# A change to a kernel

A Trainium2 kernel in Tile for eight cores. Each change is traced through the code before it is run; then its result is given, and at the end why.

## The inputs

From the reference program:

~~~python
kernel_name = 'mk_hybrid_d1_jaxref_r8_749510'
~~~

The reference program's inputs, by name, type and shape, before any split over the cores:

~~~text
L0_attn_a_h: bfloat16 [8, 512, 128]
L0_attn_a_Wl: bfloat16 [128, 128]
L0_attn_a_Wr: bfloat16 [128, 128]
L0_attn_a_att_l: bfloat16 [1, 16]
L0_attn_a_att_r: bfloat16 [1, 16]
L0_attn_a_Wf: bfloat16 [128, 128]
L0_attn_a_ln_gamma: bfloat16 [128]
L0_attn_a_ln_beta: bfloat16 [128]
L0_attn_b_Wq: bfloat16 [128, 128]
L0_attn_b_Wk: bfloat16 [128, 128]
L0_attn_b_Wv: bfloat16 [128, 128]
L0_attn_b_Wo: bfloat16 [128, 128]
L0_attn_b_bo: bfloat16 [128]
L0_ffn_router_w: bfloat16 [8, 128]
L0_ffn_w1: bfloat16 [8, 128, 512]
L0_ffn_w2: bfloat16 [8, 512, 128]
~~~

## The kernel

This version passes the check below.

~~~python
import numpy as np
import concourse.bass as bass
from concourse import mybir
F32 = mybir.dt.float32
BF16 = mybir.dt.bfloat16
U32 = mybir.dt.uint32
I32 = mybir.dt.int32
ACT = mybir.ActivationFunctionType
ALU = mybir.AluOpType
AX = mybir.AxisListType
P = 128
EPS = 1e-5
SHIFT, LO, TINY, BIG = 50.0, 1e-30, 1e-37, 1e30
BOUND = ((SHIFT + 81.0) / (128.0 * 8.0 ** -0.5)) ** 8
def input_shard_spec():
    return {"L0_attn_a_h": (("core_a", "core_b", "hbm"), None, None)}
def _consts():
    import ml_dtypes
    bf = ml_dtypes.bfloat16
    p = np.arange(P)
    ident = np.eye(P)
    upper = (p[:, None] < p[None, :]).astype(np.float32)
    incl = upper + ident
    ones = np.ones((P, P))
    block = (p[:, None] // 16 == p[None, :] // 16).astype(np.float32)
    rep16 = (p[:, None] == p[None, :] % 16).astype(np.float32)
    diag = (p[:, None] <= p[None, :]).astype(np.float32)
    off = (p[:, None] > p[None, :]).astype(np.float32)
    sel = (((p[:, None] // 8) % 4) == np.arange(4)[None, :]).astype(np.float32)
    thr = np.broadcast_to(1024.0 * np.arange(9)[None, :], (P, 9))
    iota = np.broadcast_to(np.arange(8.0)[None, :], (P, 8))
    a1 = np.concatenate([ident, block, ones, rep16], 1).astype(bf)
    head = (p[:, None] // 8 == p[None, :] // 8).astype(np.float32)
    a2 = np.concatenate([head, upper, incl, diag, off, -30000.0 * (1 - diag), -30000.0 * (1 - off)], 1).astype(bf)
    f = np.concatenate([sel, thr, iota, np.full((P, 1), EPS), np.ones((P, 1)), ident], 1).astype(np.float32)
    dim = 8
    inv = 1.0 / 10000.0 ** (np.arange(0, dim, 2, dtype=np.float32) / dim)
    fr = np.arange(512, dtype=np.float32)[:, None] * inv[None, :].astype(np.float32)
    emb = np.concatenate([fr, fr], -1)
    cos, sin = np.cos(emb).T, np.sin(emb).T
    sgn = np.where(np.arange(8) < 4, -1.0, 1.0)[:, None]
    cosT = np.tile(cos, (16, 1))
    sinT = np.tile(sin * sgn, (16, 1))
    sc = 8.0 ** -0.5
    cs = np.concatenate([cosT * sc, sinT * sc, cosT, sinT], 1).astype(bf)
    r, e = np.arange(64) // 8, np.arange(64) % 8
    base = np.stack([(e[:, None] < np.arange(8)) | ((e[:, None] == np.arange(8)) & (r[:, None] < k)) for k in range(8)])
    return a1, a2, f, cs, base.astype(np.float32)
def kernel(tc, ins, outs):
    nc = tc.nc
    out = outs[0]
    x_d = ins["L0_attn_a_h"]
    consts = _consts()
    a1_d, a2_d, f_d, cs_d, base_d = (nc.inline_tensor(v, name=f"c_{i}") for i, v in enumerate(consts))
    with (
        tc.sbuf_pool(name="cst", bufs=1) as cst,
        tc.sbuf_pool(name="wk", bufs=2) as wk,
        tc.sbuf_pool(name="hp", bufs=10) as hp,
        tc.psum_pool(name="pb", bufs=2) as pb,
        tc.psum_pool(name="py", bufs=2) as py,
        tc.psum_pool(name="ps", bufs=2) as ps,
    ):
        uid = [0]
        def nm(s):
            uid[0] += 1
            return f"{s}_{uid[0]}"
        def C(shape, dt, name):
            return cst.tile(shape, dt, name=nm(name))
        def B(shape, dt, name):
            return pb.tile(shape, dt, name=nm(name), tag="b")
        def Y(shape, dt, name):
            return py.tile(shape, dt, name=nm(name), tag="y")
        def S(shape, dt, name):
            return ps.tile(shape, dt, name=nm(name), tag="s")
        def load(eng, shape, src, name, dt=BF16):
            t = C(shape, dt, name)
            eng.dma_start(out=t[:], in_=src)
            return t
        nc.scalar.preload_act_table_set("natural_log_exp_and_others")
        x_sb = C([P, 4, P], BF16, "x_sb")
        nc.sync.dma_start(out=x_sb[:].rearrange("p (a b) d -> p a b d", b=2), in_=x_d[0].rearrange("(a p b) d -> p a b d", a=2, b=2))
        wr_raw = load(nc.scalar, [P, P], ins["L0_attn_a_Wr"][:, :], "wr_raw")
        ca = load(nc.sync, [P, 4 * P], a1_d[:, :], "ca")
        ident, block, ones, rep16 = (ca[:, i * P:(i + 1) * P] for i in range(4))
        att16 = load(nc.scalar, [16, 1], ins["L0_attn_a_att_r"][:, :].rearrange("o d -> d o"), "att16")
        wf_raw = load(nc.sync, [P, P], ins["L0_attn_a_Wf"][:, :], "wf_raw")
        cf = load(nc.sync, [P, consts[2].shape[1]], f_d[:, :], "cf", F32)
        sel4, thr, iota, one1 = cf[:, 0:4], cf[:, 4:13], cf[:, 13:21], cf[:, 22:23]
        identf = cf[:, 23:23 + P]
        epsc = C([P, 1], F32, "epsc")
        nc.vector.memset(epsc[:], EPS)
        rw_raw = load(nc.sync, [8, P], ins["L0_ffn_router_w"][:, :], "rw_raw")
        gam = load(nc.sync, [P, P], ins["L0_attn_a_ln_gamma"][:].unsqueeze(0).to_broadcast([P, P]), "gam")
        bet = load(nc.sync, [P, P], ins["L0_attn_a_ln_beta"][:].unsqueeze(0).to_broadcast([P, P]), "bet")
        wq_raw, wk_raw, wv_raw, wo_raw = (load(nc.sync, [P, P], ins["L0_attn_b_" + k][:, :], k) for k in ("Wq", "Wk", "Wv", "Wo"))
        ca2 = load(nc.sync, [P, 7 * P], a2_d[:, :], "ca2")
        w1 = C([P, 8, 512], BF16, "w1")
        w2 = C([P, 8, 4, P], BF16, "w2")
        for n, c in enumerate((0, 4)):
            nc.sync.dma_start(out=w1[:, c:c + 4], in_=ins["L0_ffn_w1"][c:c + 4].rearrange("e d f -> d e f"))
            nc.sync.dma_start(out=w2[:, c:c + 4], in_=ins["L0_ffn_w2"][c:c + 4].rearrange("e (p j) d -> p e j d", j=4))
        head, upper, incl = (ca2[:, i * P:(i + 1) * P] for i in range(3))
        masks, bars = ca2[:, 3 * P:5 * P], ca2[:, 5 * P:7 * P]
        cs = load(nc.sync, [P, 4, 512], cs_d[:, :].rearrange("p (a t) -> p a t", a=4), "cs")
        bo = load(nc.gpsimd, [P, P], ins["L0_attn_b_bo"][:].unsqueeze(0).to_broadcast([P, P]), "bo")
        pid = nc.gpsimd.partition_id()
        before = load(nc.gpsimd, [64, 8], base_d[bass.ds(pid, 1), :, :].rearrange("o p e -> (o p) e"), "before", F32)
        def H(t, a):
            return t[:, 2 * a:2 * a + 2]
        def stats(src, a0, n, mv, by_act=False):
            st = wk.tile([P, 4, 6], F32, name=nm("st"), tag="st")
            for t in range(n):
                nc.vector.bn_stats(st[:, t, :], src[:, a0 + t, :])
            for t in range(n):
                nc.vector.bn_aggr(mv[:, a0 + t, :], st[:, t, :])
            v = mv[:, a0:a0 + n, 1]
            if by_act:
                ln = wk.tile([P, n], F32, name=nm("ln"), tag="ln")
                nc.scalar.activation(ln[:], v, ACT.Ln, bias=epsc[:])
                return nc.scalar.activation(v, ln[:], ACT.Exp, scale=-0.5)
            w = wk.tile([P, n], F32, name=nm("nw_w"), tag="nw_w")
            a = wk.tile([P, n], F32, name=nm("nw_a"), tag="nw_a")
            r = wk.tile([P, n], F32, name=nm("nw_r"), tag="nw_r")
            nc.vector.tensor_scalar(w[:], v, EPS, -0.5, op0=ALU.add, op1=ALU.mult)
            nc.vector.tensor_scalar(r[:].bitcast(I32), w[:].bitcast(I32), -0.5, float(0x5F3759DF - 2**22 - 2**30), op0=ALU.mult, op1=ALU.add)
            for it in range(2):
                for t in range(n):
                    c = slice(t, t + 1)
                    nc.vector.scalar_tensor_tensor(a[:, c], r[:, c], r[:, c], w[:, c], op0=ALU.mult, op1=ALU.mult)
                for t in range(n):
                    c = slice(t, t + 1)
                    nc.vector.scalar_tensor_tensor(v[:, c] if it else r[:, c], a[:, c], 1.5, r[:, c], op0=ALU.add, op1=ALU.mult)
        def normalize(dst, src, mv, a0, n):
            for t in range(a0, a0 + n):
                last = nc.vector.tensor_scalar(dst[:, t, :], src[:, t, :], mv[:, t, 0:1], mv[:, t, 1:2], op0=ALU.subtract, op1=ALU.mult)
            return last
        def transposed(src, name):
            pt = S([P, P], BF16, "pt")
            nc.tensor.transpose(pt[:], src[:], ident)
            w = C([P, P], BF16, name)
            nc.scalar.copy(w[:], pt[:])
            return w
        mv0 = C([P, 4, 2], F32, "mv0")
        stats(x_sb, 0, 4, mv0, by_act=True)
        hn = C([P, 4, P], BF16, "hn")
        normalize(hn, x_sb, mv0, 0, 4)
        WrT = transposed(wr_raw, "WrT")
        attp = S([P, 1], F32, "attp")
        nc.tensor.matmul(attp[:], rep16[0:16, :], att16[:], start=True, stop=True)
        attf = C([P, 1], F32, "attf")
        nc.scalar.copy(attf[:], attp[:])
        Afull = C([P, P], BF16, "Afull")
        nc.scalar.activation(Afull[:], block, ACT.Copy, scale=attf[:, 0:1])
        gp = S([P, P], F32, "gp")
        nc.tensor.matmul(gp[:], wr_raw[:], Afull[:], start=True, stop=True)
        G01 = C([P, P], BF16, "G01")
        nc.scalar.activation(G01[:], gp[:], ACT.Copy, scale=0.01)
        WfT = transposed(wf_raw, "WfT")
        pt = Y([P, 512], BF16, "ptT")
        for t in range(4):
            nc.tensor.transpose(pt[:, t * P:(t + 1) * P], hn[:, t, :], ident)
        hnT = C([P, 512], BF16, "hnT")
        nc.vector.tensor_copy(hnT[:], pt[:])
        frT = Y([P, 512], F32, "frT")
        nc.tensor.matmul(frT[:], WrT[:], hnT[:], start=True, stop=True)
        lk = C([P, 512], BF16, "lk")
        nc.scalar.activation(lk[:], frT[:], ACT.Relu, scale=0.99)
        srT = S([P, 512], F32, "srT")
        nc.tensor.matmul(srT[:], G01[:], hnT[:], start=True, stop=False)
        scored = nc.tensor.matmul(srT[:], Afull[:], lk[:], start=False, stop=True)
        nmax = C([P, 1], F32, "nmax")
        nc.vector.tensor_reduce(nmax[:], srT[:], axis=AX.X, op=ALU.max, negate=True)
        pa = C([P, 512], F32, "pa")
        la = C([P, 1], F32, "la")
        nc.scalar.activation(pa[:], srT[:], ACT.Exp, bias=nmax[:], accum_out=la[:])
        scr = C([P, 512], F32, "scr")
        ctx = C([P, 1], F32, "ctx")
        nc.vector.scalar_tensor_tensor(scr[:], pa[:], 1.0, frT[:], op0=ALU.mult, op1=ALU.mult, accum_out=ctx[:])
        rl = C([P, 1], F32, "rl")
        nc.vector.reciprocal(rl[:], la[:])
        c32 = C([P, 1], F32, "c32")
        chi, clo = C([P, 1], BF16, "chi"), C([P, 1], BF16, "clo")
        nc.vector.tensor_scalar(c32[:], ctx[:], rl[:, 0:1], None, op0=ALU.mult)
        nc.vector.tensor_scalar(chi[:], ctx[:], rl[:, 0:1], None, op0=ALU.mult)
        nc.vector.tensor_tensor(clo[:], c32[:], chi[:], op=ALU.subtract)
        okp = C([P, 1], F32, "okp")
        def rotated(w):
            r = C([P, P], BF16, "rot")
            wv, rv = (t[:].rearrange("p (h u i) -> p h u i", u=2, i=4) for t in (w, r))
            nc.gpsimd.tensor_copy(rv[:, :, 0, :], wv[:, :, 1, :])
            nc.gpsimd.tensor_copy(rv[:, :, 1, :], wv[:, :, 0, :])
            return r
        ws = {}
        g, G = C([P, 2, P], F32, "g"), C([P, 2, P], BF16, "G")
        f = C([P, 2], F32, "f")
        def b_weights():
            for k, raw in (("q", wq_raw), ("ku", wk_raw), ("v", wv_raw), ("o", wo_raw)):
                ws[k] = transposed(raw, "w" + k)
            ws["qr"] = rotated(ws["q"])
            gp = S([P, 2, P], F32, "gp")
            for n, k in enumerate(("q", "ku")):
                nc.tensor.matmul(gp[:, n, :], ws[k][:], ws[k][:], start=True, stop=True)
            nc.scalar.copy(g[:], gp[:])
            nc.gpsimd.tensor_scalar(G[:], g[:], 1e4, -1e4, op0=ALU.min, op1=ALU.max)
            nc.gpsimd.tensor_tensor(G[:], G[:], head.unsqueeze(1).to_broadcast([P, 2, P]), op=ALU.mult)
        def b_norms():
            g2p = S([P, 2, P], F32, "g2p")
            for n in range(2):
                nc.tensor.matmul(g2p[:, n, :], G[:, n, :], G[:, n, :], start=True, stop=True)
            for n in range(2):
                nc.scalar.activation(g[:, n, :], g2p[:, n, :], ACT.Square, accum_out=f[:, n:n + 1])
        def b_bound():
            fb = C([P, 2], BF16, "fb")
            nc.gpsimd.tensor_copy(fb[:], f[:])
            fh_ = S([P, 2], F32, "fhead")
            nc.tensor.matmul(fh_[:], head, fb[:], start=True, stop=True)
            nc.scalar.copy(f[:], fh_[:])
            nc.gpsimd.tensor_scalar(okp[:], f[:, 0:1], f[:, 1:2], BOUND, op0=ALU.mult, op1=ALU.is_le)
        def b_key_weights():
            wk_ok = C([P, P], BF16, "wk_ok")
            nc.gpsimd.tensor_scalar(wk_ok[:], wk_raw[:], okp[:, 0:1], None, op0=ALU.mult)
            ws["k"] = transposed(wk_ok, "wk")
            ws["kr"] = rotated(ws["k"])
        with tc.issue_after(scored.ins):
            b_weights()
        fh = Y([P, P], F32, "fh")
        nc.tensor.matmul(fh[:], chi[:].to_broadcast([P, P]), WfT[:], start=True, stop=False)
        nc.tensor.matmul(fh[:], clo[:].to_broadcast([P, P]), WfT[:], start=False, stop=True)
        xb = C([P, 4, P], F32, "xb")
        nc.gpsimd.tensor_tensor(xb[:], x_sb[:], bet[:].unsqueeze(1).to_broadcast([P, 4, P]), op=ALU.add)
        y = C([P, 4, P], F32, "y")
        z = C([P, 4, P], F32, "z")
        x1 = C([P, 4, P], F32, "x1")
        mv1 = C([P, 4, 2], F32, "mv1")
        def attn_a_y(a):
            for t in (2 * a, 2 * a + 1):
                nc.vector.scalar_tensor_tensor(y[:, t, :], x_sb[:, t, :], mv0[:, t, 1:2], fh[:], op0=ALU.mult, op1=ALU.add)
        def attn_a_tail(a, by_act):
            stats(y, 2 * a, 2, mv1, by_act)
            for t in (2 * a, 2 * a + 1):
                nc.vector.scalar_tensor_tensor(z[:, t, :], y[:, t, :], mv1[:, t, 0:1], gam[:], op0=ALU.subtract, op1=ALU.mult)
            for t in (2 * a, 2 * a + 1):
                nc.vector.scalar_tensor_tensor(x1[:, t, :], z[:, t, :], mv1[:, t, 1:2], xb[:, t, :], op0=ALU.mult, op1=ALU.add)
        rsum = C([8, 1], F32, "rsum")
        rwc = C([8, P], F32, "rwc")
        rwT = C([P, 8], F32, "rwT")
        def router_weights():
            nc.vector.tensor_reduce(rsum[:], rw_raw[:], axis=AX.X, op=ALU.add)
            nc.vector.tensor_scalar(rsum[:], rsum[:], 1.0 / P, None, op0=ALU.mult)
            nc.vector.tensor_scalar(rwc[:], rw_raw[:], rsum[:, 0:1], None, op0=ALU.subtract)
            ptr = S([P, 8], F32, "ptr")
            nc.tensor.transpose(ptr[:], rwc[:], identf[0:8, 0:8])
            nc.vector.tensor_copy(rwT[:], ptr[:])
        def warm(n, after):
            w = B([P, 4, 256], F32, "warm")
            with tc.issue_after(after.ins):
                for i in range(n):
                    nc.tensor.matmul(w[:, i % 4, :], ident, ca[:, 0:256], start=True, stop=True)
        class Moe:
            def __init__(self, x_in, dst):
                self.x_in, self.dst = x_in, dst
                self.mv = C([P, 4, 2], F32, "mv")
                self.xn = C([P, 4, P], BF16, "xn")
                self.xTf = C([P, 4, P], F32, "xTf")
                self.xnT = C([P, 4, P], BF16, "xnT")
                self.top = C([P, 4, 8], F32, "top")
                self.idx = C([P, 4, 8], U32, "idx")
                self.mk = C([P, 4, 2, 8], BF16, "mk")
                self.M = C([P, 4, 8], BF16, "M")
                self.ybf = C([P, 2, 8, 2, P], BF16, "ybf")
                self.D = C([P, 4, 8, P], BF16, "D")
                self.cw = C([P, 4, 8], F32, "cw")
                self.cwb = C([P, 4, 8], BF16, "cwb")
                self.sum = C([P, 4, P], F32, "sum")
            def prep(self, a, by_act=False, fill=False):
                pf = S([P, 2, P], F32, "pf")
                for b in range(2):
                    t_ = nc.tensor.transpose(pf[:, b, :], self.x_in[:, 2 * a + b, :], identf)
                self.rstd = stats(self.x_in, 2 * a, 2, self.mv, by_act)
                if fill:
                    warm(8, t_)
                normalize(self.xn, self.x_in, self.mv, 2 * a, 2)
                pt = S([P, 2, P], BF16, "ptx")
                for b in range(2):
                    t_ = nc.tensor.transpose(pt[:, b, :], self.xn[:, 2 * a + b, :], ident)
                if fill:
                    warm(2, t_)
                nc.vector.tensor_copy(H(self.xnT, a), pt[:])
                nc.vector.tensor_copy(H(self.xTf, a), pf[:])
            def route(self, a):
                lg = S([P, 2, 8], F32, "lg")
                for b in range(2):
                    nc.tensor.matmul(lg[:, b, :], self.xTf[:, 2 * a + b, :], rwT[:], start=True, stop=True)
                for b in range(2):
                    nc.vector.max(self.top[:, 2 * a + b, :], lg[:, b, :])
                for b in range(2):
                    nc.vector.max_index(self.idx[:, 2 * a + b, :], self.top[:, 2 * a + b, :], lg[:, b, :])
                mk = H(self.mk, a)
                nc.vector.tensor_tensor(mk, H(self.idx, a)[:, :, 0:2].unsqueeze(3).to_broadcast([P, 2, 2, 8]),
                                        iota.unsqueeze(1).unsqueeze(1).to_broadcast([P, 2, 2, 8]), op=ALU.is_equal)
                nc.vector.tensor_tensor(H(self.M, a), mk[:, :, 0, :], mk[:, :, 1, :], op=ALU.add)
            def counts(self, ok=None):
                n = P + (2 if ok is not None else 0)
                M = self.M
                cp = S([8, n], F32, "cp")
                for t in range(4):
                    nc.tensor.matmul(cp[:, 0:P], M[:, t, :], ones, start=t == 0, stop=t == 3, skip_group_check=True)
                if ok is not None:
                    nc.tensor.matmul(cp[:, P:n], ones[:, 0:8], ok, start=True, stop=True, skip_group_check=True)
                cnt = C([8, n], F32, "cnt")
                nc.vector.tensor_copy(cnt[:], cp[:])
                allc = C([64, n], F32, "allc")
                with tc.collective(replica_groups=[list(range(8))], shared_outs=[allc[:]], sems=1) as cc:
                    (recv,) = cc.sems
                    inc = cc.remote_dma_broadcast_einops(allc[:], cnt[:], remote_sem=recv, repeat="R p f -> S (R p) f")
                    cc.wait_inc(recv, inc, acquire=[allc[:]])
                rk = S([P, 2, 2, 8], F32, "rk")
                Mv = M[:].rearrange("p (a b) e -> p a b e", b=2)
                def mm(o, l, r, **kw):
                    nc.tensor.matmul(o, l, r, skip_group_check=True, **kw)
                mm(rk[:], upper, Mv[:, :, 1:2, :].to_broadcast([P, 2, 2, 8]), start=True, stop=False)
                mm(rk[:, :, 0, :], upper, Mv[:, :, 0, :], start=False, stop=False)
                mm(rk[:, :, 1, :], incl, Mv[:, :, 0, :], start=False, stop=False)
                for b in range(2):
                    mm(rk[:, 1, :, :], ones, Mv[:, 0, b:b + 1, :].to_broadcast([P, 2, 8]), start=False, stop=False)
                top, wt = self.top, C([P, 4, 2], F32, "wt")
                nc.vector.tensor_tensor(wt[:, :, 0], top[:, :, 0], top[:, :, 1], op=ALU.subtract)
                nc.vector.tensor_tensor(wt[:, :, 0], wt[:, :, 0], self.mv[:, :, 1], op=ALU.mult)
                nc.scalar.activation(wt[:, :, 0], wt[:, :, 0], ACT.Tanh, scale=0.5)
                nc.vector.tensor_scalar(wt[:, :, 1], wt[:, :, 0], -0.5, 0.5, op0=ALU.mult, op1=ALU.add)
                nc.vector.tensor_scalar(wt[:, :, 0], wt[:, :, 0], 0.5, 0.5, op0=ALU.mult, op1=ALU.add)
                mm(rk[:], allc[:, 0:P], before[:].unsqueeze(1).unsqueeze(1).to_broadcast([64, 2, 2, 8]), start=False, stop=True)
                rk4 = rk[:].rearrange("p a b e -> p (a b) e")
                mkr = C([P, 4, 2, 8], F32, "mkr")
                nc.vector.tensor_tensor(mkr[:], self.mk[:], rk4.unsqueeze(2).to_broadcast([P, 4, 2, 8]), op=ALU.mult)
                pos = C([P, 8], F32, "pos")
                nc.vector.tensor_reduce(pos[:], mkr[:].rearrange("p t k e -> p (t k) e"), axis=AX.X, op=ALU.add)
                ge = C([P, 8, 9], F32, "ge")
                nc.vector.tensor_tensor(ge[:], pos[:].unsqueeze(2).to_broadcast([P, 8, 9]), thr.unsqueeze(1).to_broadcast([P, 8, 9]), op=ALU.is_ge)
                oh = C([P, 8, 8], F32, "oh")
                nc.vector.tensor_tensor(oh[:], ge[:, :, 0:8], ge[:, :, 1:9], op=ALU.subtract)
                nc.vector.tensor_tensor(oh[:], oh[:], wt[:].rearrange("p t k -> p (t k)").unsqueeze(2).to_broadcast([P, 8, 8]), op=ALU.mult)
                ohv = oh[:].rearrange("p (t k) c -> p t k c", k=2)
                nc.vector.tensor_tensor(self.cw[:], ohv[:, :, 0, :], ohv[:, :, 1, :], op=ALU.add)
                nc.vector.tensor_copy(self.cwb[:], self.cw[:])
                return allc
            def up(self, a, c):
                hps = B([P, 4, 256], F32, "hps")
                for j in range(4):
                    nc.tensor.matmul(hps[:, j, :], w1[:, c, j::4], H(self.xnT, a).rearrange("p b q -> p (b q)"), start=True, stop=True)
                ht = hp.tile([P, 4, 2, P], BF16, name=nm("ht"), tag="ht")
                self.last = nc.scalar.activation(ht[:].rearrange("p j b q -> p (j b q)"), hps[:].rearrange("p j q -> p (j q)"), ACT.Gelu)
                return ht
            def down(self, a, c, ht, keep, pool):
                if c >= keep:
                    yp = Y([P, 2, P], F32, "yd")
                else:
                    if c % 2 == 0:
                        self.yp = Y([P, 2, 2, P], F32, "yp")
                    yp = self.yp[:, c % 2]
                for b in range(2):
                    for j in range(4):
                        nc.tensor.matmul(yp[:, b, :], ht[:, j, b, :], w2[:, c, j, :], start=j == 0, stop=j == 3)
                d, s = H(self.dst, a), H(self.sum, a)
                if c >= keep:
                    for b in range(2):
                        nc.vector.scalar_tensor_tensor(d[:, b, :] if c == 7 else s[:, b, :], yp[:, b, :], self.cw[:, 2 * a + b, c:c + 1],
                                                       s[:, b, :], op0=ALU.mult, op1=ALU.add)
                elif c % 2:
                    nc.scalar.copy(self.ybf[:, a, c - 1:c + 1], self.yp[:])
                if c == keep - 1:
                    self.gather(a, keep, d if keep == 8 else s, pool)
            def gather(self, a, n, d, pool):
                D = H(self.D, a)
                for b, lo, hi, eng in pool:
                    eng.tensor_tensor(D[:, b, lo:hi], ident.unsqueeze(1).to_broadcast([P, hi - lo, P]),
                                      self.cwb[:, 2 * a + b, lo:hi].unsqueeze(2).to_broadcast([P, hi - lo, P]), op=ALU.mult)
                acc = S([P, 2, P], F32, "acc")
                for b in range(2):
                    for c in range(n):
                        nc.tensor.matmul(acc[:, b, :], D[:, b, c, :], self.ybf[:, a, c, b, :], start=c == 0, stop=c == n - 1)
                nc.vector.tensor_tensor(d, acc[:], H(self.x_in, a), op=ALU.add)
            def work(self, a, keep, pool):
                return [(lambda c=c: self.up(a, c), lambda ht, c=c: self.down(a, c, ht, keep, pool)) for c in range(8)]
        x2 = C([P, 4, P], F32, "x2")
        xq = C([P, 4, P], BF16, "xq")
        xqT = C([P, 512], BF16, "xqT")
        qk = C([P, 2, 512], BF16, "qk")
        k4 = C([P, 4, 512], BF16, "k4")
        va = C([P, 4, 16, 9], BF16, "va")
        nc.gpsimd.memset(va[:], 1.0)
        shift = C([P, 1], F32, "shift")
        nc.gpsimd.memset(shift[:], -SHIFT)
        tiny = C([1, P], BF16, "tiny")
        nc.gpsimd.memset(tiny[:], TINY)
        sums = C([1, 32, 9], BF16, "sums")
        nc.gpsimd.memset(sums[:], 0.0)
        nc.gpsimd.memset(sums[:, :, 8], 1.0)
        x2b = C([P, 4, P], F32, "x2b")
        mv2 = C([P, 4, 2], F32, "mv2")
        okb = C([P, 2], F32, "okb")
        okh = C([P, 2], BF16, "okh")
        ready = [None]
        def b_qk(a, wk_, wkr_):
            sl = slice(256 * a, 256 * a + 256)
            pa_ = S([P, 2, 256], F32, "qk_a")
            nc.tensor.matmul(pa_[:, 0, :], ws["q"][:], xqT[:, sl], start=True, stop=True)
            nc.tensor.matmul(pa_[:, 1, :], wk_[:], xqT[:, sl], start=True, stop=True)
            t1 = wk.tile([P, 2, 256], BF16, name=nm("t1"), tag="t1")
            nc.vector.tensor_tensor(t1[:], pa_[:], cs[:, 0:4:2, sl], op=ALU.mult)
            pr_ = S([P, 2, 256], F32, "qk_r")
            nc.tensor.matmul(pr_[:, 0, :], ws["qr"][:], xqT[:, sl], start=True, stop=True)
            nc.tensor.matmul(pr_[:, 1, :], wkr_[:], xqT[:, sl], start=True, stop=True)
            t2 = wk.tile([P, 2, 256], BF16, name=nm("t2"), tag="t2")
            nc.vector.tensor_tensor(t2[:], pr_[:], cs[:, 1:4:2, sl], op=ALU.mult)
            nc.vector.tensor_tensor(qk[:, :, sl], t1[:], t2[:], op=ALU.add)
            for i in range(4):
                ready[0] = nc.vector.tensor_scalar(k4[:, i, sl], qk[:, 1, sl], sel4[:, i:i + 1], None, op0=ALU.mult)
        def b_prep(a, by_act=False):
            stats(x2, 2 * a, 2, mv2, by_act)
            normalize(xq, x2, mv2, 2 * a, 2)
            nc.gpsimd.tensor_tensor(H(x2b, a), H(x2, a), bo[:].unsqueeze(1).to_broadcast([P, 2, P]), op=ALU.add)
            pt = S([P, 2, P], BF16, "ptq")
            for b in range(2):
                nc.tensor.transpose(pt[:, b, :], xq[:, 2 * a + b, :], ident)
            sl = slice(256 * a, 256 * a + 256)
            nc.vector.tensor_copy(xqT[:, sl].rearrange("p (q b) -> p b q", b=2), pt[:])
            b_qk(a, ws["k"], ws["kr"])
            vp = S([P, 2, P], F32, "vp")
            for n in range(2):
                nc.tensor.matmul(vp[:, n, :], xqT[:, (2 * a + n) * P:(2 * a + n + 1) * P], ws["v"][:], start=True, stop=True)
            nc.vector.tensor_copy(va[:, 2 * a:2 * a + 2, :, 0:8], vp[:].rearrange("p n (h d) -> p n h d", d=8))
        def new_op():
            op = Y([P, 2, 16, 9], F32, "op")
            nc.tensor.matmul(op[:].rearrange("p n h d -> p (n h d)"), tiny[:], sums[:].rearrange("o h d -> o (h d)"), start=True, stop=False, skip_group_check=True)
            return op
        def b_attend(a, on_pe):
            op = new_op()
            blocks = [(0, 0, 256), (1, 128, 128)] if a == 0 else [(1, 256, 128), (2, 256, 256), (3, 384, 128)]
            units = []
            for j, q0, nq in blocks:
                per = 512 // nq
                banks = [(j, q0, nq, g, range(i, i + per)) for i in range(0, 4, per) for g in range(4)]
                units += [banks[n:n + 2] for n in range(0, len(banks), 2)]
            last = [None]
            def scores(u):
                sp = B([P, 2, 512], F32, "sp")
                j, q0, nq = u[0][:3]
                m0 = q0 - j * P
                barred = units.index(u) in on_pe
                if barred:
                    for b in range(2):
                        nc.tensor.matmul(sp[:, b, :], ident, bars[:, m0:m0 + nq].unsqueeze(1).to_broadcast([P, 512 // nq, nq]),
                                         start=True, stop=False, skip_group_check=True)
                for n in range(len(u[0][4])):
                    for b, (j, q0, nq, g, hs) in enumerate(u):
                        gs = slice(32 * g, 32 * g + 32)
                        nc.tensor.matmul(sp[:, b, n * nq:(n + 1) * nq], k4[gs, hs[n], j * P:(j + 1) * P], qk[gs, 0, q0:q0 + nq],
                                         start=not barred, stop=True, tile_position=(32 * g, 0), skip_group_check=barred)
                pr = hp.tile([P, 2, 512], BF16, name=nm("pr"), tag="ht")
                last[0] = nc.scalar.activation(pr[:].rearrange("p a q -> p (a q)"), sp[:].rearrange("p a q -> p (a q)"), ACT.Exp, bias=shift[:])
                if barred:
                    return pr
                prv = pr[:].rearrange("p a (n q) -> p (a n) q", q=nq)
                with tc.issue_after(ready[0].ins):
                    nc.vector.tensor_tensor(prv, prv, masks[:, m0:m0 + nq].unsqueeze(1).to_broadcast([P, 1024 // nq, nq]), op=ALU.mult)
                return pr
            def values(u, pr):
                for b, (j, q0, nq, g, hs) in enumerate(u):
                    for n, i in enumerate(hs):
                        for q in range(0, nq, P):
                            qb = (q0 + q) // P - 2 * a
                            h = 4 * g + i
                            nc.tensor.matmul(op[:, qb, h, :], pr[:, b, n * nq + q:n * nq + q + P], va[:, j, h, :],
                                             start=False, stop=True, skip_group_check=True)
            stream([(lambda u=u: scores(u), lambda pr, u=u: values(u, pr)) for u in units])
            return op, last[0]
        def b_attend_safe(a):
            op = new_op()
            neg = C([P, 2, P], F32, "neg")
            nc.vector.tensor_scalar(neg[:, 0, :], upper, BIG, -BIG, op0=ALU.mult, op1=ALU.add)
            nc.vector.tensor_scalar(neg[:, 1, :], upper, -BIG, None, op0=ALU.mult)
            for qb in (2 * a, 2 * a + 1):
                k0 = 1 if qb == 0 else 0
                blocks = range(k0, 2)
                for g in range(4):
                    gs = slice(32 * g, 32 * g + 32)
                    sp = B([P, 4, 2, P], F32, "sps")
                    for i in range(4):
                        nc.tensor.matmul(sp[:, i, k0:2, :], qk[gs, 0, qb * P:(qb + 1) * P], k4[gs, i, (qb - 1 + k0) * P:(qb + 1) * P],
                                         start=True, stop=True, tile_position=(32 * g, 0))
                    sm = wk.tile([P, 4, 2, P], F32, name=nm("sm"), tag="sm")
                    nc.vector.tensor_tensor(sm[:, :, k0:2, :], sp[:, :, k0:2, :], neg[:, k0:2, :].unsqueeze(1).to_broadcast([P, 4, 2 - k0, P]), op=ALU.add)
                    mx = wk.tile([P, 4], F32, name=nm("mx"), tag="mx")
                    nc.vector.tensor_reduce(mx[:], sm[:, :, k0:2, :], axis=AX.XY, op=ALU.max, negate=True)
                    pr = hp.tile([P, 4, 2, P], BF16, name=nm("prs"), tag="ht")
                    pt = S([P, 4, 2, P], BF16, "pts")
                    for i in range(4):
                        nc.scalar.activation(pr[:, i, k0:2, :], sm[:, i, k0:2, :], ACT.Exp, bias=mx[:, i:i + 1])
                        for kb in blocks:
                            nc.tensor.transpose(pt[:, i, kb, :], pr[:, i, kb, :], ident)
                    pk = hp.tile([P, 4, 2, P], BF16, name=nm("pks"), tag="ht")
                    nc.vector.tensor_copy(pk[:, :, k0:2, :], pt[:, :, k0:2, :])
                    for i in range(4):
                        for kb in blocks:
                            h = 4 * g + i
                            nc.tensor.matmul(op[:, qb - 2 * a, h, :], pk[:, i, kb, :], va[:, qb - 1 + kb, h, :],
                                             start=False, stop=True, skip_group_check=True)
            return op
        def b_out(a, op, x3, watch):
            rl2 = wk.tile([P, 2, 16], F32, name=nm("rl2"), tag="rl2")
            nc.vector.reciprocal(rl2[:], op[:, :, :, 8])
            ob = wk.tile([P, 2, P], BF16, name=nm("ob"), tag="ob")
            nc.vector.tensor_tensor(ob[:].rearrange("p n (h d) -> p n h d", d=8), op[:, :, :, 0:8], rl2[:].unsqueeze(3).to_broadcast([P, 2, 16, 8]), op=ALU.mult)
            if watch:
                t = wk.tile([P, 2, 16], F32, name=nm("okt"), tag="okt")
                nc.vector.scalar_tensor_tensor(t[:], op[:, :, :, 8], LO, ones[:, 0:32].rearrange("p (n h) -> p n h", n=2), op0=ALU.is_ge, op1=ALU.mult,
                                               accum_out=okb[:, a:a + 1])
                nc.vector.tensor_tensor(okh[:, a:a + 1], okb[:, a:a + 1], okp[:], op=ALU.mult)
            pt = S([P, 2, P], BF16, "pto")
            for n in range(2):
                nc.tensor.transpose(pt[:, n, :], ob[:, n, :], ident)
            obT = wk.tile([P, 256], BF16, name=nm("obT"), tag="obT")
            nc.vector.tensor_copy(obT[:], pt[:].rearrange("p n q -> p (n q)"))
            pp = S([P, 2, P], F32, "pp")
            for b in range(2):
                nc.tensor.matmul(pp[:, b, :], obT[:, b::2], ws["o"][:], start=True, stop=True)
            nc.vector.tensor_tensor(H(x3, a), pp[:], H(x2b, a), op=ALU.add)
        def stream(work, lag=2):
            held = []
            for first, second in work:
                held.append((second, first()))
                if len(held) > lag:
                    f, r = held.pop(0)
                    f(r)
            for f, r in held:
                f(r)
        def store(x4, a):
            every = C([P, 8, 256], BF16, "every")
            with tc.collective(replica_groups=[list(range(8))], shared_outs=[every[:]], sems=1) as cc:
                (recv,) = cc.sems
                inc = cc.remote_dma_broadcast_einops(every[:], H(x4, a).rearrange("p t d -> p (t d)"), remote_sem=recv, repeat="R p f -> S p R f")
                cc.wait_inc(recv, inc, acquire=[every[:]])
            ov = out[:, :, :].rearrange("r (a p b) d -> a p r (b d)", a=2, b=2)[a]
            nc.sync.dma_start(out=ov[:, 0:4], in_=every[:, 0:4, :])
            nc.scalar.dma_start(out=ov[:, 4:8], in_=every[:, 4:8, :])
        m1 = Moe(x1, x2)
        router_weights()
        attn_a_y(0)
        attn_a_tail(0, True)
        m1.prep(0, True, True)
        with tc.issue_after(m1.rstd.ins):
            nc.scalar.preload_act_table_set("gelu_and_others")
            b_norms()
            attn_a_y(1)
            attn_a_tail(1, False)
            m1.prep(1)
            m1.route(0)
            m1.route(1)
            m1.counts()
            b_bound()
            b_key_weights()
            first = ((0, 0, 8, nc.vector), (1, 0, 6, nc.gpsimd), (1, 6, 8, nc.vector))
            stream(m1.work(0, 8, first))
            b_prep(0)
            stream(m1.work(1, 6, ((0, 0, 6, nc.gpsimd), (1, 0, 6, nc.gpsimd))), 1)
        with tc.issue_after(m1.last.ins):
            nc.scalar.preload_act_table_set("natural_log_exp_and_others")
            b_prep(1)
        x3 = C([P, 4, P], F32, "x3")
        x4 = C([P, 4, P], BF16, "x4")
        m2 = Moe(x3, x4)
        with tc.issue_after(m1.last.ins):
            op0, _ = b_attend(0, (0, 1, 2, 3, 4, 5))
            b_out(0, op0, x3, True)
            m2.prep(0, True)
            m2.rstd0 = m2.rstd
            m2.route(0)
            op1, last = b_attend(1, ())
        b_out(1, op1, x3, True)
        m2.prep(1)
        m2.route(1)
        with tc.issue_after(last.ins), tc.issue_after(m2.rstd0.ins):
            nc.scalar.preload_act_table_set("gelu_and_others")
            allc = m2.counts(okh[:])
            fp = S([1, 2], F32, "fp")
            nc.tensor.matmul(fp[:], one1[0:64, :], allc[:, P:P + 2], start=True, stop=True)
            fs = C([1, 1], F32, "fs")
            fl = C([1, 1], I32, "fl")
            nc.vector.tensor_reduce(fs[:], fp[:], axis=AX.X, op=ALU.add)
            nc.vector.tensor_scalar(fl[:], fs[:], 2.0 * 64 * 32 * P - 0.5, None, op0=ALU.is_lt)
            flag = nc.values_load(fl[0:1, 0:1], min_val=0, max_val=1)
            stream(m2.work(0, 8, first))
            store(x4, 0)
            stream(m2.work(1, 6, ((0, 0, 6, nc.vector), (1, 0, 6, nc.gpsimd))), 1)
            store(x4, 1)
        with tc.If(flag > 0):
            x3s = C([P, 4, P], F32, "x3s")
            x4s = C([P, 4, P], BF16, "x4s")
            m3 = Moe(x3s, x4s)
            kur = rotated(ws["ku"])
            for a in range(2):
                b_qk(a, ws["ku"], kur)
                b_out(a, b_attend_safe(a), x3s, False)
                m3.prep(a)
                m3.route(a)
            m3.counts()
            for a in range(2):
                stream(m3.work(a, 8, first))
                store(x4s, a)
~~~

## The check

Each version is built for the chip and then run in the instruction-level simulator with its race detector on. The run must end, and the outputs must be finite and agree with the reference within bounds. A version can fail by a data race, a semaphore race, a deadlock, NaN or inf, wrong values, a read of memory that it has not written, or a refusal by the build. The simulator fills memory that was never written with NaN and refuses most reads of bytes that still belong to an earlier tile. Tile gives a tile its slot at its first write; tiles of one tag take their slots in the order in which the code first writes them, while other ready work may be reordered; a deadlock over slots is found when the kernel is built. The race detector takes semaphore waits and drains, with what follows from them, as order. Queue order serves between TensorE's matmuls and transposes, except in the row-tile case below; on another engine it does not order a compute instruction's write after an earlier compute instruction's read, whatever the distance. It also counts as data races, when nothing orders them, two engines on one PSUM bank and 32-partition quadrant, reads included; two matmuls from different row tiles of one tiling mode into one bank and quadrant; and two Pool instructions in which different Q7 cores both read or both write the same 16 partitions, the cores being counted from each operand's start partition. A wait on an engine's compute instruction covers its earlier compute instructions. Most reads of SBUF or PSUM bytes last written under another tensor's name are refused, padding included.

## Change 1, to the kernel above

~~~diff
--- before.py
+++ after.py
@@ -183,23 +183,28 @@
         nc.vector.tensor_scalar(c32[:], ctx[:], rl[:, 0:1], None, op0=ALU.mult)
         nc.vector.tensor_scalar(chi[:], ctx[:], rl[:, 0:1], None, op0=ALU.mult)
         nc.vector.tensor_tensor(clo[:], c32[:], chi[:], op=ALU.subtract)
-        okp = C([P, 1], F32, "okp")
+        okp, selok = C([P, 1], F32, "okp"), C([P, 4], F32, "selok")
         def rotated(w):
             r = C([P, P], BF16, "rot")
-            wv, rv = (t[:].rearrange("p (h u i) -> p h u i", u=2, i=4) for t in (w, r))
+            wv, rv = (t.rearrange("p (h u i) -> p h u i", u=2, i=4) for t in (w, r[:]))
             nc.gpsimd.tensor_copy(rv[:, :, 0, :], wv[:, :, 1, :])
             nc.gpsimd.tensor_copy(rv[:, :, 1, :], wv[:, :, 0, :])
-            return r
+            return r[:]
         ws = {}
         g, G = C([P, 2, P], F32, "g"), C([P, 2, P], BF16, "G")
         f = C([P, 2], F32, "f")
         def b_weights():
-            for k, raw in (("q", wq_raw), ("ku", wk_raw), ("v", wv_raw), ("o", wo_raw)):
-                ws[k] = transposed(raw, "w" + k)
-            ws["qr"] = rotated(ws["q"])
+            pt = S([P, 4, P], BF16, "ptw")
+            wT = C([P, 4, P], BF16, "wT")
+            for n, (k, raw) in enumerate((("q", wq_raw), ("k", wk_raw), ("v", wv_raw), ("o", wo_raw))):
+                nc.tensor.transpose(pt[:, n, :], raw[:], ident)
+                ws[k] = wT[:, n, :]
+            nc.scalar.copy(wT[:], pt[:])
+            for k in "qk":
+                ws[k + "r"] = rotated(ws[k])
             gp = S([P, 2, P], F32, "gp")
-            for n, k in enumerate(("q", "ku")):
-                nc.tensor.matmul(gp[:, n, :], ws[k][:], ws[k][:], start=True, stop=True)
+            for n, k in enumerate(("q", "k")):
+                nc.tensor.matmul(gp[:, n, :], ws[k], ws[k], start=True, stop=True)
             nc.scalar.copy(g[:], gp[:])
             nc.gpsimd.tensor_scalar(G[:], g[:], 1e4, -1e4, op0=ALU.min, op1=ALU.max)
             nc.gpsimd.tensor_tensor(G[:], G[:], head.unsqueeze(1).to_broadcast([P, 2, P]), op=ALU.mult)
@@ -216,11 +221,7 @@
             nc.tensor.matmul(fh_[:], head, fb[:], start=True, stop=True)
             nc.scalar.copy(f[:], fh_[:])
             nc.gpsimd.tensor_scalar(okp[:], f[:, 0:1], f[:, 1:2], BOUND, op0=ALU.mult, op1=ALU.is_le)
-        def b_key_weights():
-            wk_ok = C([P, P], BF16, "wk_ok")
-            nc.gpsimd.tensor_scalar(wk_ok[:], wk_raw[:], okp[:, 0:1], None, op0=ALU.mult)
-            ws["k"] = transposed(wk_ok, "wk")
-            ws["kr"] = rotated(ws["k"])
+            nc.gpsimd.tensor_scalar(selok[:], sel4, okp[:, 0:1], None, op0=ALU.mult)
         with tc.issue_after(scored.ins):
             b_weights()
         fh = Y([P, P], F32, "fh")
@@ -272,13 +273,15 @@
                 self.cw = C([P, 4, 8], F32, "cw")
                 self.cwb = C([P, 4, 8], BF16, "cwb")
                 self.sum = C([P, 4, P], F32, "sum")
-            def prep(self, a, by_act=False, fill=False):
+            def lead(self, a, by_act=False, fill=False):
                 pf = S([P, 2, P], F32, "pf")
                 for b in range(2):
                     t_ = nc.tensor.transpose(pf[:, b, :], self.x_in[:, 2 * a + b, :], identf)
-                self.rstd = stats(self.x_in, 2 * a, 2, self.mv, by_act)
+                (nc.scalar.copy if by_act else nc.vector.tensor_copy)(H(self.xTf, a), pf[:])
                 if fill:
                     warm(8, t_)
+            def prep(self, a, by_act=False, fill=False):
+                self.rstd = stats(self.x_in, 2 * a, 2, self.mv, by_act)
                 normalize(self.xn, self.x_in, self.mv, 2 * a, 2)
                 pt = S([P, 2, P], BF16, "ptx")
                 for b in range(2):
@@ -286,7 +289,6 @@
                 if fill:
                     warm(2, t_)
                 nc.vector.tensor_copy(H(self.xnT, a), pt[:])
-                nc.vector.tensor_copy(H(self.xTf, a), pf[:])
             def route(self, a):
                 lg = S([P, 2, 8], F32, "lg")
                 for b in range(2):
@@ -323,6 +325,12 @@
                 mm(rk[:, :, 1, :], incl, Mv[:, :, 0, :], start=False, stop=False)
                 for b in range(2):
                     mm(rk[:, 1, :, :], ones, Mv[:, 0, b:b + 1, :].to_broadcast([P, 2, 8]), start=False, stop=False)
+                self.slots = allc, rk
+                return allc
+            def weights(self):
+                allc, rk = self.slots
+                def mm(o, l, r, **kw):
+                    nc.tensor.matmul(o, l, r, skip_group_check=True, **kw)
                 top, wt = self.top, C([P, 4, 2], F32, "wt")
                 nc.vector.tensor_tensor(wt[:, :, 0], top[:, :, 0], top[:, :, 1], op=ALU.subtract)
                 nc.vector.tensor_tensor(wt[:, :, 0], wt[:, :, 0], self.mv[:, :, 1], op=ALU.mult)
@@ -343,7 +351,6 @@
                 ohv = oh[:].rearrange("p (t k) c -> p t k c", k=2)
                 nc.vector.tensor_tensor(self.cw[:], ohv[:, :, 0, :], ohv[:, :, 1, :], op=ALU.add)
                 nc.vector.tensor_copy(self.cwb[:], self.cw[:])
-                return allc
             def up(self, a, c):
                 hps = B([P, 4, 256], F32, "hps")
                 for j in range(4):
@@ -401,21 +408,21 @@
         okb = C([P, 2], F32, "okb")
         okh = C([P, 2], BF16, "okh")
         ready = [None]
-        def b_qk(a, wk_, wkr_):
+        def b_qk(a, sel):
             sl = slice(256 * a, 256 * a + 256)
             pa_ = S([P, 2, 256], F32, "qk_a")
-            nc.tensor.matmul(pa_[:, 0, :], ws["q"][:], xqT[:, sl], start=True, stop=True)
-            nc.tensor.matmul(pa_[:, 1, :], wk_[:], xqT[:, sl], start=True, stop=True)
+            nc.tensor.matmul(pa_[:, 0, :], ws["q"], xqT[:, sl], start=True, stop=True)
+            nc.tensor.matmul(pa_[:, 1, :], ws["k"], xqT[:, sl], start=True, stop=True)
             t1 = wk.tile([P, 2, 256], BF16, name=nm("t1"), tag="t1")
             nc.vector.tensor_tensor(t1[:], pa_[:], cs[:, 0:4:2, sl], op=ALU.mult)
             pr_ = S([P, 2, 256], F32, "qk_r")
-            nc.tensor.matmul(pr_[:, 0, :], ws["qr"][:], xqT[:, sl], start=True, stop=True)
-            nc.tensor.matmul(pr_[:, 1, :], wkr_[:], xqT[:, sl], start=True, stop=True)
+            nc.tensor.matmul(pr_[:, 0, :], ws["qr"], xqT[:, sl], start=True, stop=True)
+            nc.tensor.matmul(pr_[:, 1, :], ws["kr"], xqT[:, sl], start=True, stop=True)
             t2 = wk.tile([P, 2, 256], BF16, name=nm("t2"), tag="t2")
             nc.vector.tensor_tensor(t2[:], pr_[:], cs[:, 1:4:2, sl], op=ALU.mult)
             nc.vector.tensor_tensor(qk[:, :, sl], t1[:], t2[:], op=ALU.add)
             for i in range(4):
-                ready[0] = nc.vector.tensor_scalar(k4[:, i, sl], qk[:, 1, sl], sel4[:, i:i + 1], None, op0=ALU.mult)
+                ready[0] = nc.vector.tensor_scalar(k4[:, i, sl], qk[:, 1, sl], sel[:, i:i + 1], None, op0=ALU.mult)
         def b_prep(a, by_act=False):
             stats(x2, 2 * a, 2, mv2, by_act)
             normalize(xq, x2, mv2, 2 * a, 2)
@@ -425,10 +432,10 @@
                 nc.tensor.transpose(pt[:, b, :], xq[:, 2 * a + b, :], ident)
             sl = slice(256 * a, 256 * a + 256)
             nc.vector.tensor_copy(xqT[:, sl].rearrange("p (q b) -> p b q", b=2), pt[:])
-            b_qk(a, ws["k"], ws["kr"])
+            b_qk(a, selok)
             vp = S([P, 2, P], F32, "vp")
             for n in range(2):
-                nc.tensor.matmul(vp[:, n, :], xqT[:, (2 * a + n) * P:(2 * a + n + 1) * P], ws["v"][:], start=True, stop=True)
+                nc.tensor.matmul(vp[:, n, :], xqT[:, (2 * a + n) * P:(2 * a + n + 1) * P], ws["v"], start=True, stop=True)
             nc.vector.tensor_copy(va[:, 2 * a:2 * a + 2, :, 0:8], vp[:].rearrange("p n (h d) -> p n h d", d=8))
         def new_op():
             op = Y([P, 2, 16, 9], F32, "op")
@@ -524,7 +531,7 @@
             nc.vector.tensor_copy(obT[:], pt[:].rearrange("p n q -> p (n q)"))
             pp = S([P, 2, P], F32, "pp")
             for b in range(2):
-                nc.tensor.matmul(pp[:, b, :], obT[:, b::2], ws["o"][:], start=True, stop=True)
+                nc.tensor.matmul(pp[:, b, :], obT[:, b::2], ws["o"], start=True, stop=True)
             nc.vector.tensor_tensor(H(x3, a), pp[:], H(x2b, a), op=ALU.add)
         def stream(work, lag=2):
             held = []
@@ -548,22 +555,25 @@
         router_weights()
         attn_a_y(0)
         attn_a_tail(0, True)
+        m1.lead(0, True, True)
         m1.prep(0, True, True)
         with tc.issue_after(m1.rstd.ins):
             nc.scalar.preload_act_table_set("gelu_and_others")
             b_norms()
             attn_a_y(1)
             attn_a_tail(1, False)
-            m1.prep(1)
+            m1.lead(1)
             m1.route(0)
             m1.route(1)
             m1.counts()
+            m1.prep(1)
+            m1.weights()
             b_bound()
-            b_key_weights()
             first = ((0, 0, 8, nc.vector), (1, 0, 6, nc.gpsimd), (1, 6, 8, nc.vector))
-            stream(m1.work(0, 8, first))
-            b_prep(0)
-            stream(m1.work(1, 6, ((0, 0, 6, nc.gpsimd), (1, 0, 6, nc.gpsimd))), 1)
+            work = m1.work(0, 8, first)
+            last = m1.work(1, 6, ((0, 0, 6, nc.gpsimd), (1, 0, 6, nc.gpsimd)))
+            work += last[:2] + [(lambda: b_prep(0), lambda r: None)] + last[2:]
+            stream(work)
         with tc.issue_after(m1.last.ins):
             nc.scalar.preload_act_table_set("natural_log_exp_and_others")
             b_prep(1)
@@ -573,16 +583,19 @@
         with tc.issue_after(m1.last.ins):
             op0, _ = b_attend(0, (0, 1, 2, 3, 4, 5))
             b_out(0, op0, x3, True)
+            m2.lead(0)
             m2.prep(0, True)
             m2.rstd0 = m2.rstd
             m2.route(0)
             op1, last = b_attend(1, ())
         b_out(1, op1, x3, True)
-        m2.prep(1)
+        m2.lead(1)
         m2.route(1)
         with tc.issue_after(last.ins), tc.issue_after(m2.rstd0.ins):
             nc.scalar.preload_act_table_set("gelu_and_others")
             allc = m2.counts(okh[:])
+            m2.prep(1)
+            m2.weights()
             fp = S([1, 2], F32, "fp")
             nc.tensor.matmul(fp[:], one1[0:64, :], allc[:, P:P + 2], start=True, stop=True)
             fs = C([1, 1], F32, "fs")
@@ -598,13 +611,14 @@
             x3s = C([P, 4, P], F32, "x3s")
             x4s = C([P, 4, P], BF16, "x4s")
             m3 = Moe(x3s, x4s)
-            kur = rotated(ws["ku"])
             for a in range(2):
-                b_qk(a, ws["ku"], kur)
+                b_qk(a, sel4)
                 b_out(a, b_attend_safe(a), x3s, False)
+                m3.lead(a)
                 m3.prep(a)
                 m3.route(a)
             m3.counts()
+            m3.weights()
             for a in range(2):
                 stream(m3.work(a, 8, first))
                 store(x4s, a)
~~~

### Trace

1. Hunks in order.
 - `okp, selok`: new F32 SBUF tile [P,4].
 - `rotated`: takes and returns APs.
 - `b_weights`: four transposes into one S tile `ptw`, one copy to `wT` [P,4,P] BF16; both rotations done here; Gram matmuls on `ws["k"]`.
 - `b_bound`: Pool writes `selok`; `b_key_weights` goes.
 - `prep` splits into `lead` (tile `pf`, copy to `xTf`, long warm-up) and `prep`.
 - `counts` stops before the last `rk` matmul; `weights` does it and the gate arithmetic.
 - `b_qk(a, sel)`: unscaled key weights, a chosen selector.
 - Drivers: `counts` before `prep(1)`, one merged stream for `m1`, the guarded branch adapted.

2. `b_weights`: is `ptw` legal? [P,4,P] BF16 is 1024 bytes per partition, one bank. Each transpose writes 128 BF16 values at byte offsets 0, 256, 512 and 768: aligned, unit step, even length. The Trainium skill (PSUM) says such 2-byte transposes land at their own addresses; nothing accumulates, so a cleared written-bit costs nothing. `nc.scalar.copy(wT[:], pt[:])` reads all 512 written columns and writes SBUF. Legal.

3. Names and shapes: `ws[k] = wT[:, n, :]` is a [P,P] AP with unit inner step. `w.rearrange(...)` works on an AP, as `x_sb[:].rearrange` does, and every remaining use (`ws["q"]`, `ws["k"]`, `ws["v"]`, `ws["o"]`, `ws["qr"]`, `ws["kr"]`) dropped its `[:]`. `"ku"`, `kur` and `wk_ok` have no reader left. `transposed` survives for WrT and WfT and still returns a tile, indexed `WrT[:]`.

4. Do the Pool copies in `rotated` clash across cores? All operands start at partition 0, so core k handles partitions 16k to 16k+15 in each; no other core touches them. `selok` reads `sel4` and `okp`, also from partition 0 and both in SBUF; `okp` is written by the preceding Pool line, and Tile orders that read after write. Pool sees no PSUM operand.

5. Does moving the guard change the keys? Before, row p of `wk_raw` was scaled by `okp[p]`, and row p is output partition p of K. `head` is block-diagonal over eight partitions, so `okp` is constant within a head, and the rotation swaps halves inside a head. Scaling after the rotary sum therefore gives the same zero or one factor per partition. `k4[:, i, sl]` = `qk[:,1]` × `selok[:, i]` applies it, and the scores read only `k4` and `qk[gs, 0]`. With factor 1 the values are those of before. The guarded branch passes `sel4`, giving unscaled keys as `ku` did.

6. Who writes `selok` before `b_qk`? `b_bound()` precedes the stream holding `b_prep(0)`, and all four columns are written. It in turn reads `f`, written by `b_norms` and then by the `fh_` copy. Settled.

7. `lead`/`prep`: `route` needs `xTf`, `rwT`, `iota`. `m1.lead(0)` and `m1.lead(1)` write both halves of `xTf` before `route(0)` and `route(1)`; `x1` half 1 is written by `attn_a_tail(1)` first. Logits never used `xn`. For the gate, the rstd enters only in `weights`, by `self.mv[:, :, 1]` over four blocks: `prep(0)` and `prep(1)` both precede `m1.weights()`. For `m2`, `lead(0)`, `prep(0)`, `lead(1)`, `counts`, `prep(1)`, `weights` does the same; `m3` prepares both halves before counts. `m1.rstd` is read right after `prep(0)`, while it is the Ln/Exp activation; `m2.rstd0` is saved before `prep(1)` puts None into `rstd`. The ACT copy of `pf` in `m1.lead(0)` reads PSUM and writes F32 SBUF.

8. Can S, with two slots, deadlock now that `rk` stays open across `prep(1)`? First writes run lg, lg, cp, rk, ptx, fhead. `cp` is freed by the `cnt` copy, which needs only the matmuls. `rk` takes the other slot. `ptx` then gets `cp`'s slot and is freed by the `xnT` copy, which does not need `rk`. `weights` allocates no S tile; its last matmul needs `allc` from the collective, whose send reads `cnt`, already copied. Its reader `mkr` frees `rk`. `fhead` follows. For `m2`, cp, rk, ptx, fp run alike. No cycle.

9. Could `ptx` damage the open `rk` group? The transposes clear written-bits only in their own bank, and tiles are padded to a bank. Inside `rk`, the start matmul covers all 32 columns and the closing one adds with `start=False`. The matmul order is unchanged.

10. Merged stream, lag 2: items 0–7 are half 0, 8–9 are up(1,0) and up(1,1), 10 is `b_prep(0)`, 11–16 are the rest, 17 in all. At item 0 nothing pops; item 2 pops down(0,0). Item 8 pops down(0,6); item 9 pops down(0,7), whose `c == keep - 1` calls `gather(0)` and writes `x2` half 0. Item 10 then reads it: written in time. Item 10 pops down(1,0), which opens a new `yp` at even c; item 12 pops the no-op `lambda r: None`. The tail drains down(1,6) and down(1,7), writing `x2` half 1 before `b_prep(1)`.

11. Slots there: up to three `ht` live of ten; `hps` is freed by its Gelu; `yp` pairs follow one another on Y, and `b_prep` takes none. On S come acc, ptq, qk_a, qk_r, vp, each freed by a Vector op that waits on nothing later. `self.last` ends as up(1,7)'s Gelu, so the later table switch keeps its anchor. The list `last` is rebound only after use, and closures bind `c=c`. `b_prep(0)` runs without `by_act`, so no Ln/Exp meets the Gelu table.

12. `allc` for the flag is still returned by `counts`; `fp` reads [64,2] after the acquire. The semaphore lines in `counts` are untouched.

13. Weighing: no fault follows from the printed lines. The riskiest new access is the final accumulation into `rk` after `prep(1)`, closed by the second S slot that `cp` frees; next is `b_prep(0)` inside the stream, closed by item 9 popping down(0,7). The forecast is that the version passes.

Verdict before the run: it passes the check (chance of passing: 87 in 100).

### Result

The version passed the check.

## Why change 1 passed

A near version read memory that it had not written, or went out of bounds:

~~~text
concourse.bass_interp.WorkerFailure: Worker process crashed during simulation: 1 (exit code 1), 2 (exit code 1), 3 (exit code 1), 4 (exit code 1), 5 (exit code 1), 6 (exit code 1), 7 (exit code 1), 8 (exit code 1)
Worker 1 raised RuntimeError: Attempt to read data for sbuf tensor x2_67_259 (id: 62) accessed memory that's uninitialized
(The other workers' errors are in this exception's `raised`, and on stderr.)
~~~

From that version to this one:

~~~diff
--- before.py
+++ after.py
@@ -326,4 +326,10 @@
                 for b in range(2):
                     mm(rk[:, 1, :, :], ones, Mv[:, 0, b:b + 1, :].to_broadcast([P, 2, 8]), start=False, stop=False)
+                self.slots = allc, rk
+                return allc
+            def weights(self):
+                allc, rk = self.slots
+                def mm(o, l, r, **kw):
+                    nc.tensor.matmul(o, l, r, skip_group_check=True, **kw)
                 top, wt = self.top, C([P, 4, 2], F32, "wt")
                 nc.vector.tensor_tensor(wt[:, :, 0], top[:, :, 0], top[:, :, 1], op=ALU.subtract)
@@ -346,5 +352,4 @@
                 nc.vector.tensor_tensor(self.cw[:], ohv[:, :, 0, :], ohv[:, :, 1, :], op=ALU.add)
                 nc.vector.tensor_copy(self.cwb[:], self.cw[:])
-                return allc
             def up(self, a, c):
                 hps = B([P, 4, 256], F32, "hps")
@@ -563,9 +568,10 @@
             m1.counts()
             m1.prep(1)
+            m1.weights()
             b_bound()
             first = ((0, 0, 8, nc.vector), (1, 0, 6, nc.gpsimd), (1, 6, 8, nc.vector))
             work = m1.work(0, 8, first)
-            work += [(lambda: b_prep(0), lambda r: None)]
-            work += m1.work(1, 6, ((0, 0, 6, nc.gpsimd), (1, 0, 6, nc.gpsimd)))
+            last = m1.work(1, 6, ((0, 0, 6, nc.gpsimd), (1, 0, 6, nc.gpsimd)))
+            work += last[:2] + [(lambda: b_prep(0), lambda r: None)] + last[2:]
             stream(work)
         with tc.issue_after(m1.last.ins):
@@ -590,4 +596,5 @@
             allc = m2.counts(okh[:])
             m2.prep(1)
+            m2.weights()
             fp = S([1, 2], F32, "fp")
             nc.tensor.matmul(fp[:], one1[0:64, :], allc[:, P:P + 2], start=True, stop=True)
@@ -612,4 +619,5 @@
                 m3.route(a)
             m3.counts()
+            m3.weights()
             for a in range(2):
                 stream(m3.work(a, 8, first))
~~~

The place most likely to break is `b_prep(0)` inside the merged `m1` stream. It reads half 0 of `x2`, which only `self.gather(a, keep, d if keep == 8 else s, pool)` writes, from within `down(0, 7)`. `stream` calls `first()` before it pops, and pops only when `len(held) > lag`, with lag 2. At an item's `first()`, the second functions of the two items before it have therefore not run.

In the near version `b_prep(0)` followed the eight half-0 items directly, as item 8. `down(0, 6)` popped only after it and `down(0, 7)` one item later, so `stats(x2, ...)` was traced before any write of `x2`. Its message, a read of uninitialized `x2_67_259`, fits that.

Here `work += last[:2] + [(lambda: b_prep(0), lambda r: None)] + last[2:]` makes it item 10. Item 9 pops `down(0, 7)`, so the gather comes first in the code and Tile orders the read after it. Two items in between are exactly what the lag needs.

The `weights` split also differs between the two versions. It touches no `x2` access, so the `x2` fault is removed by the new place of `b_prep(0)` alone. It mends a second read of the same kind, which the printed message does not name: in the near version the gate arithmetic inside `counts()` read `self.mv[:, :, 1]` over all four blocks before `prep(1)` had written the last two, for `m1` and for `m2`.

The trace in hindsight. The forecast was right. Step 10 decided it: item 9 pops `down(0, 7)`, item 10 reads `x2`. Recounted, the 17 items and the pops agree.
Step 7 closed the other read that the near version left open, that of `self.mv` before `prep(1)`.
Step 11's "up to three `ht` live of ten" is an upper bound and holds: `b_prep(0)` holds a place in `held` without an `ht`, so near it the number is lower.
Step 8's S order `lg, lg, cp, rk, ptx, fhead` leaves out the `pf` of `lead(1)` and `g2p` before it; these precede the listed run, and the conclusion is unaffected.

The pass settles the slot doubt of step 8, at the build, and the open `rk` group of step 9 for the simulator; on a chip, the kernel was not run.

To carry over. When a step is inserted into a lagged software pipeline, count which deferred second halves have been traced before its first half runs; a step whose first half reads the result of the last deferred half needs at least `lag` items in between.
